# A change to a kernel

A Trainium2 kernel in raw Bass. Each change is traced through the code before it is run; then its result is given, and at the end why.

## The inputs

From the reference program:

~~~python
kernel_name = 'mk_gnn_ffn_d2_gnn_r32_59a282'
~~~

The reference program's inputs, by name, type and shape:

~~~text
x: float32 [3125, 256]
src: int32 [53125]
dst: int32 [53125]
L0_gnn_Wq: float32 [256, 256]
L0_gnn_bq: float32 [256]
L0_gnn_Wk: float32 [256, 256]
L0_gnn_bk: float32 [256]
L0_gnn_Wv: float32 [256, 256]
L0_gnn_bv: float32 [256]
L0_ffn_W_fx: float32 [256, 512]
L0_ffn_b_fx: float32 [512]
L0_ffn_W_x: float32 [256, 512]
L0_ffn_b_x: float32 [512]
L0_ffn_W_slice: float32 [64, 64]
L0_ffn_b_slice: float32 [64]
L0_ffn_W_q: float32 [64, 64]
L0_ffn_W_k: float32 [64, 64]
L0_ffn_W_v: float32 [64, 64]
L0_ffn_W_out: float32 [512, 256]
L0_ffn_b_out: float32 [256]
L0_ffn_temperature: float32 [1, 8, 1, 1]
L1_gnn_Wq: float32 [2, 256, 256]
L1_gnn_Wk: float32 [2, 256, 256]
L1_gnn_Wv: float32 [2, 256, 256]
L1_gnn_Wo: float32 [2, 256, 256]
L1_gnn_ln_g: float32 [2, 256]
L1_gnn_ln_b: float32 [2, 256]
L1_gnn_w1: float32 [256, 1024]
L1_gnn_b1: float32 [1024]
L1_gnn_w2: float32 [1024, 256]
L1_gnn_b2: float32 [256]
L1_ffn_W_gat: float32 [256, 16]
L1_ffn_att_src: float32 [4, 4]
L1_ffn_att_dst: float32 [4, 4]
L1_ffn_b_gat: float32 [16]
L1_ffn_ln_gamma: float32 [16]
L1_ffn_ln_beta: float32 [16]
L1_ffn_W1: float32 [4, 256, 512]
L1_ffn_b1: float32 [4, 512]
L1_ffn_W2: float32 [4, 512, 256]
L1_ffn_b2: float32 [4, 256]
L1_ffn_edge_index: int32 [2, 32768]
~~~

## The kernel

This version passes the check below. Parts that the changes do not touch are left out, as marked.

~~~python
from contextlib import ExitStack
import numpy as np
import concourse.bass as bass
from concourse import mybir
F32 = mybir.dt.float32
F16 = mybir.dt.float16
I32 = mybir.dt.int32
ALU = mybir.AluOpType
ACT = mybir.ActivationFunctionType
AX = mybir.AxisListType
N = 3125
P = 125
T = N // P
D = 256
KD = D // 128
G = 5
GT = T // G
GN = GT * P
SPLIT = ((0, 3 * P), (3 * P, GN))
NN = N * N
CELLS = 128 * N * T
LOWER = 1024.0
# ... lines 23 to 31 stand in the diff
    with nc.Block() as block:
        @block.sync
        def _(sp):
            for ph in phases:
                if "sync" in ph:
                    ph["sync"](sp)
        @block.scalar
        def _(act):
# ... lines 40 to 58 left out
def wait_from(eng, sem, value):
    if not (isinstance(value, int) and value <= 0):
        eng.wait_ge(sem, value)
# ... lines 62 to 65 left out
def wait_apart(eng, sem, value, passed):
    eng.wait_ge(sem, value)
    eng.sem_inc(passed, 1)
class Chip:
    def __init__(self, nc, ctx):
        self.nc, self.ctx, self.sems = nc, ctx, []
    def sem(self, name):
        self.sems.append(self.nc.alloc_semaphore(name))
        return self.sems[-1]
# ... lines 75 to 78 left out
def sb(nc, ctx, name, shape, dt=F32):
    return ctx.enter_context(nc.sbuf_tensor(name, shape, dt))
def ps(nc, ctx, name, shape):
    return ctx.enter_context(nc.psum_tensor(name, shape, F32))
def rows(ap, n):
    return ap.rearrange("(o n) -> o n", o=1).to_broadcast([n, ap.shape[0]])
def setup_phase(c, ident, ones, fold):
    zeroed, made = c.sem("zeroed"), c.sem("made")
    def gpsimd(pool):
        pool.memset(ident[:, :], 0.0).then_inc(zeroed, 1)
        pool.memset(fold[:, :], 0.0).then_inc(zeroed, 1)
        pool.memset(ones[:, :], 1.0).then_inc(zeroed, 1)
        pool.wait_ge(zeroed, 3)
        pool.affine_select(out=ident[:, :], in_=ident[:, :], compare_op=ALU.not_equal, fill=1.0, base=0,
                           pattern=[[-1, 128]], channel_multiplier=1).then_inc(made, 1)
        for q in range(4):
            pool.wait_ge(made, q + 1)
            pool.affine_select(out=fold[:, :], in_=fold[:, :], compare_op=ALU.not_equal, fill=1.0,
                               base=-32 * q, pattern=[[-1, 32]], channel_multiplier=1).then_inc(made, 1)
    return dict(gpsimd=gpsimd)
COLS = 6
def clear_phase(c, mats, zero, ident, diag_of):
    zset, looped = c.sem("zset"), c.sem("looped")
    cleared = [c.sem(f"cleared{i}") for i in range(len(mats))]
    def vector(dve):
        dve.memset(zero[:, :], 0.0).then_inc(zset, 1)
    def sync(sp):
        sp.wait_ge(zset, 1)
        for i, m in enumerate(mats):
# ... lines 108 to 110 left out
            if m is diag_of:
                sp.wait_ge(cleared[i], 16 * T)
                w = m[0:NN, :].rearrange("(r n) o -> r (n o)", n=N)
                for t in range(T):
                    sp.dma_start(w[t * P:(t + 1) * P, t * P:(t + 1) * P], ident[0:P, 0:P]).then_inc(looped, 16)
        sp.wait_ge(looped, 16 * T)
    return dict(vector=vector, sync=sync), cleared
# ... lines 118 to 136 left out
    def gpsimd(pool):
        pool.iota(spare[:, :], pattern=[[0, 1]], base=NN, channel_multiplier=1,
                  allow_small_or_imprecise_dtypes=True).then_inc(spared, 1)
        pool.memset(weight[:, :], 1.0).then_inc(spared, 1)
        pool.wait_ge(spared, 2)
        pool.affine_select(out=weight[:, :], in_=weight[:, :], compare_op=ALU.is_ge, fill=1.0 + LOWER, base=0,
                           pattern=[[1, lanes]], channel_multiplier=-1).then_inc(weighed, 1)
# ... lines 144 to 184 left out
    return dict(sync=sync, gpsimd=gpsimd, vector=vector, tensor=tensor), chosen
# ... lines 186 to 192 left out
    def gpsimd(pool):
        for clear in cleared:
            pool.wait_ge(clear, 16 * T)
        def turn(i):
            for u in range(COLS):
                if chosen is not None and u == 0:
                    pool.wait_ge(chosen, 3 * i + 3)
                pool.tensor_copy(slot_idx[:, u:u + 1], idx_all[0:lanes, bass.ds(i * COLS + u, 1)]).then_inc(staged, 1)
                pool.tensor_copy(slot_val[:, u:u + 1], val_all[0:lanes, bass.ds(i * COLS + u, 1)]).then_inc(staged, 1)
                wait_from(pool, landed[u % M], 16 * (COLS // M * i + u // M))
                wait_apart(pool, staged, 2 * COLS * i + 2 * (u + 1), passed)
                pool.indirect_dma_start(mats[u % M], bass.IndirectOffsetOnAxis(ap=slot_idx[:, u:u + 1], axis=0),
                                        slot_val[:, u:u + 1], None, compute_op=ALU.add).then_inc(landed[u % M], 16)
        peeled(pool, turns, turn)
        for m in range(M):
            pool.wait_ge(landed[m], 16 * turns * COLS // M)
    return dict(gpsimd=gpsimd)
# ... lines 210 to 231 left out
    def gpsimd(pool):
        if M == 2:
            for t in range(T):
                b = t % 2
                pool.wait_ge(loaded[b], 32 * (t // 2 + 1))
                pool.tensor_tensor(cnt[:, b, 0, :], cnt[:, b, 0, :], cnt[:, b, 1, :], ALU.add).then_inc(summed, 1)
# ... lines 238 to 258 left out
    return dict(sync=sync, gpsimd=gpsimd, vector=vector, scalar=scalar)
def norm_phase(nc, c, ctx, tag, x, h, scratch, gamma=None, beta=None):
    st = sb(nc, ctx, f"stats{tag}", [P, 3, T])
    gb = sb(nc, ctx, f"gb{tag}", [P, 2, D]) if gamma is not None else None
    done, sq, root, gin = (c.sem(f"{v}{tag}") for v in ("ln", "ln_sq", "ln_root", "ln_gb"))
# ... lines 264 to 297 left out
    return dict(sync=sync, vector=vector, scalar=scalar)
def transpose_group(pe, hs, bank, ident, ready, free, turned):
    for k in range(KD):
        for s, (lo, hi) in enumerate(SPLIT):
# ... lines 302 to 305 left out
def project_phase(nc, c, ctx, tag, h, w_dst, w_src, w_val, biases, scale, feat, v, ident, bank):
# ... lines 307 to 312 left out
    part = sb(nc, ctx, f"part{tag}", [128, 4, 2, GN], F16)
    (win, staged, turned, ht_ok, q_mm, v_mm, q_full, q_high, q_low, v_out, kept, bcol_ok) = (
        c.sem(f"{x}{tag}") for x in ("p_w", "p_stage", "p_turn", "p_ht", "p_q", "p_v", "p_full", "p_high", "p_low",
# ... lines 316 to 318 left out
    def sync(sp):
# ... lines 320 to 326 left out
        def group(g):
            for q in range(4):
                sp.wait_ge(q_low, 4 * g + q + 1)
                sp.wait_ge(q_high, 4 * g + q + 1)
                for hl in range(2):
                    sp.dma_start(feat[q // 2][hl][(q % 2) * 128:(q % 2 + 1) * 128, bass.ds(g * GN, GN)],
                                 part[:, q, hl, :]).then_inc(kept, 16)
        peeled(sp, G, group)
        sp.wait_ge(kept, 16 * 8 * G)
    def gpsimd(pool):
        def group(g):
            wait_from(pool, turned, 4 * g)
            for j in range(GT):
                pool.tensor_copy(hs[:, j, :], h[:, bass.ds(g * GT + j, 1), :].rearrange("p o n -> p (o n)")).then_inc(staged, 1)
        peeled(pool, G, group)
# ... lines 342 to 367 left out
    def scalar(act):
        if biases:
            act.wait_ge(win, 16 * nw)
            act.mul(bcol[:, 0, :], bcol[:, 0, :], scale).then_inc(bcol_ok, 1)
            act.wait_ge(bcol_ok, 1)
        def group(g):
            wait_from(act, v_mm, GT * g)
            for k in range(KD):
                for s, (lo, hi) in enumerate(SPLIT):
                    act.wait_ge(turned, 4 * g + 2 * k + s + 1)
                    act.copy(ht[:, k, lo:hi], bank[2 * k + s][:, 0:hi - lo]).then_inc(ht_ok, 1)
            for q in range(4):
                for s, (lo, hi) in enumerate(SPLIT):
# ... lines 381 to 383 left out
                    src = bank[4 + 2 * (q % 2) + s][:, 0:hi - lo]
                    sc = scale if q < 2 else 1.0
                    act.activation(full[:, q % 2, lo:hi], src, ACT.Identity, scale=sc,
                                   bias=bcol[:, q // 2, q % 2:q % 2 + 1] if biases else 0.0).then_inc(q_full, 1)
        peeled(act, G, group)
    def vector(dve):
        if biases:
            dve.wait_ge(win, 16 * nw)
        def group(g):
            for q in range(4):
# ... lines 394 to 396 left out
                dve.tensor_copy(part[:, q, 0, :], full[:, q % 2, :]).then_inc(q_high, 1)
                dve.wait_ge(q_high, 4 * g + q + 1)
                dve.tensor_tensor(part[:, q, 1, :], full[:, q % 2, :], part[:, q, 0, :], ALU.subtract).then_inc(q_low, 1)
            for j in range(GT):
                dve.wait_ge(v_mm, GT * g + j + 1)
                out = v[0:P, bass.ds(g * GT + j, 1), :].rearrange("p o n -> p (o n)")
                if biases:
                    dve.tensor_tensor(out, bank[vbank[j]][0:P, 0:D], brow[:, :], ALU.add).then_inc(v_out, 1)
                else:
# ... lines 406 to 416 stand in the diff
    PT = sb(nc, ctx, f"PT{tag}", [P, 3, 4 * P])
# ... lines 418 to 433 stand in the diff
        fd = [f.rearrange("(h d) n -> d h n", d=32) for f in feat[0]]
        fs = [f.rearrange("(h d) n -> d h n", d=32) for f in feat[1]]
# ... lines 436 to 451 stand in the diff
            sp.dma_start(wo[:, :, :], w_out.rearrange("(k p) n -> p k n", p=128)).then_inc(a_in, 16)
        if dot:
            for r in range(4):
# ... lines 455 to 717 stand in the diff
        pool.tensor_copy(hs[:, j, :], h[:, bass.ds(g * GT + j, 1), :].rearrange("p o n -> p (o n)")).then_inc(staged, 1)
def turned_out(act, g, ht, bank, turned, ht_ok):
    for k in range(KD):
        for s, (lo, hi) in enumerate(SPLIT):
            act.wait_ge(turned, 4 * g + 2 * k + s + 1)
            act.copy(ht[:, k, lo:hi], bank[2 * k + s][:, 0:hi - lo]).then_inc(ht_ok, 1)
def ffn_phase(nc, c, ctx, tag, h, x, w1, b1, w2, b2, func, experts, hidden, gate, ident, bank):
    E, M = experts, hidden // 128
    w1s = sb(nc, ctx, f"w1{tag}", [128, KD, E, hidden])
# ... lines 727 to 733 left out
    (win, staged, turned, ht_ok, up_mm, up_out, down_mm, down_b, down_out) = (
        c.sem(f"{v}{tag}") for v in ("f_w", "f_stage", "f_turn", "f_ht", "f_up", "f_mid", "f_down", "f_plus", "f_x"))
# ... lines 736 to 743 left out
    def gpsimd(pool):
        def group(g):
            stage_rows(pool, g, h, hs, turned, staged)
        peeled(pool, G, group)
# ... lines 748 to 778 left out
    def scalar(act):
        act.wait_ge(win, 64 * E)
        def group(g):
            wait_from(act, up_mm, U * E * g)
            turned_out(act, g, ht, bank, turned, ht_ok)
            for e in range(E):
                wait_from(act, down_mm, GT * (E * g + e))
                for m in range(M):
                    for s, (lo, hi) in enumerate(SPLIT):
                        act.wait_ge(up_mm, U * (E * g + e) + 2 * m + s + 1)
                        act.activation(mid[:, m, lo:hi], bank[(2 * m + s) % 4][:, 0:hi - lo], func,
                                       bias=b1s[:, e, m:m + 1]).then_inc(up_out, 1)
        peeled(act, G, group)
    def vector(dve):
        dve.wait_ge(win, 64 * E)
        def group(g):
            for e in range(E):
                for j in range(GT):
                    i = e * GT + j
                    n = E * GT * g + i
                    row = x[0:P, bass.ds(g * GT + j, 1), :].rearrange("p o n -> p (o n)")
                    dve.wait_ge(down_mm, n + 1)
                    dve.tensor_tensor(plus[:, i % 2, :], bank[4 + i % 4][0:P, 0:D], b2s[:, e, :], ALU.add).then_inc(down_b, 1)
                    dve.wait_ge(down_b, n + 1)
                    if gate is None:
                        dve.tensor_tensor(row, row, plus[:, i % 2, :], ALU.add).then_inc(down_out, 1)
# ... lines 805 to 811 left out
    return dict(sync=sync, gpsimd=gpsimd, tensor=tensor, scalar=scalar, vector=vector)
SH, SG = 8, 64
SI = SH * SG
SM = SI // 128
def slice_phase(nc, c, ctx, tag, h, a, swt, token, norm, ident, ones, bank):
# ... lines 817 to 846 left out
    def gpsimd(pool):
        pool.memset(wsl[:, :], 0.0).then_inc(wz, 1)
        def group(g):
            stage_rows(pool, g, h, hs, turned, staged)
        peeled(pool, G, group)
# ... lines 852 to 902 left out
    def scalar(act):
        act.wait_ge(win, 16 * 15)
        def group(g):
# ... lines 906 to 908 left out
            for m in range(SM):
                for s, (lo, hi) in enumerate(SPLIT):
                    n = 2 * m + s
                    act.wait_ge(xm_mm, 8 * g + n + 1)
                    act.activation(xm[:, m, lo:hi], bank[n % 4][:, 0:hi - lo], ACT.Identity,
                                   bias=bx[:, m:m + 1]).then_inc(xm_out, 1)
# ... lines 915 to 925 left out
    def vector(dve):
        def heads(ap):
# ... lines 928 to 972 left out
    return dict(sync=sync, gpsimd=gpsimd, tensor=tensor, scalar=scalar, vector=vector)
def token_phase(nc, c, ctx, a, token, norm, mix, ident, bank):
    block = sb(nc, ctx, "block", [128, SM, 128])
    w3 = sb(nc, ctx, "w3", [128, 3, 128])
    wo = sb(nc, ctx, "wo_s", [128, SM, D])
# ... lines 978 to 993 left out
    def gpsimd(pool):
        pool.memset(w3[:, :, :], 0.0).then_inc(wz, 1)
        pool.memset(block[:, :, :], 0.0).then_inc(wz, 1)
# ... lines 997 to 1005 left out
        for lo, hi in halves:
# ... lines 1007 to 1019 left out
        for lo, hi in halves:
# ... lines 1021 to 1029 left out
        for lo, hi in halves:
# ... lines 1031 to 1066 left out
    return dict(sync=sync, gpsimd=gpsimd, tensor=tensor, scalar=scalar, vector=vector)
def spread_phase(nc, c, ctx, a, swt, mix, x, bank):
    part = sb(nc, ctx, "part_s", [128, SM, GN])
# ... lines 1070 to 1074 left out
    def gpsimd(pool):
        def group(g):
            wait_from(pool, mm_ok, GT * g)
            for m in range(SM):
                pool.tensor_copy(part[:, m, :], swt[:, m, bass.ds(g * GN, GN)]).then_inc(staged, 1)
        peeled(pool, G, group)
# ... lines 1081 to 1089 left out
    def vector(dve):
        dve.wait_ge(win, 16)
        def group(g):
            for j in range(GT):
                n = GT * g + j
                row = x[0:P, bass.ds(n, 1), :].rearrange("p o n -> p (o n)")
# ... lines 1096 to 1101 left out
    return dict(sync=sync, gpsimd=gpsimd, tensor=tensor, vector=vector)
RH, RE = 4, 4
RF = RH * RE
def router_phase(nc, c, ctx, h, a, vpad, nas, nad, nad5, ident, bank):
# ... lines 1106 to 1120 left out
    def gpsimd(pool):
        pool.wait_ge(prep, 1)
        for hd in range(RH):
            pool.affine_select(out=spread[:, hd, :], in_=spread[:, hd, :], compare_op=ALU.is_ge, fill=0.0,
                               base=-RE * hd, pattern=[[0, 128]], channel_multiplier=1).then_inc(masked, 1)
            pool.wait_ge(masked, 2 * hd + 1)
            pool.affine_select(out=spread[:, hd, :], in_=spread[:, hd, :], compare_op=ALU.is_ge, fill=0.0,
                               base=RE * hd + RE - 1, pattern=[[0, 128]], channel_multiplier=-1).then_inc(masked, 1)
        def group(g):
            stage_rows(pool, g, h, hs, turned, staged)
        peeled(pool, G, group)
# ... lines 1132 to 1157 left out
    def scalar(act):
        def group(g):
# ... lines 1160 to 1165 left out
            for hd in range(RH):
                for s, (lo, hi) in enumerate(SPLIT):
                    n = 2 * hd + s
                    act.wait_ge(row_mm, 2 * RH * g + n + 1)
                    act.copy(nas[:, hd, bass.ds(g * GN + lo, hi - lo)], bank[n % 4][:, 0:hi - lo]).then_inc(row_out, 1)
        peeled(act, G, group)
    def vector(dve):
        dve.wait_ge(win, 48)
        dve.tensor_scalar(spread[:, :, :].rearrange("p h n -> p (h n)"), asrc[:, 0:1].to_broadcast([RF, RH * 128]), -1.0,
                          None, ALU.mult).then_inc(prep, 1)
# ... lines 1176 to 1185 left out
        for hd in range(RH):
            dve.tensor_tensor(p3[:, :, hd, :], vpad[:, :, hd, 0:RE],
                              adst[:, hd * RE:(hd + 1) * RE].unsqueeze(1).to_broadcast([P, T, RE]), ALU.mult).then_inc(fin, 1)
        dve.wait_ge(fin, 1 + RH)
        dve.tensor_reduce(nad[:, :], prod[:, :].rearrange("p (n e) -> p n e", e=RE), AX.X, ALU.add, negate=True).then_inc(fin, 1)
        dve.wait_ge(fin, 2 + RH)
        dve.tensor_scalar(nad5[:, :], nad[:, :], 0.2, None, ALU.mult).then_inc(fin, 1)
    return dict(sync=sync, gpsimd=gpsimd, tensor=tensor, scalar=scalar, vector=vector)
def gate_phase(nc, c, ctx, a, agg, gate):
# ... lines 1195 to 1200 left out
    more = sb(nc, ctx, "more_g", [P, T])
    win, step, act_ok = c.sem("g_win"), c.sem("g_step"), c.sem("g_act")
# ... lines 1203 to 1205 left out
    def vector(dve):
# ... lines 1207 to 1211 left out
        def row(i):
# ... lines 1213 to 1231 left out
        for e in range(RE):
            first = True
            for j in range(RE):
# ... lines 1235 to 1237 left out
                if first:
                    then(dve.tensor_tensor(rank[:, :, e], s[:, :, j], s[:, :, e], op))
                    first = False
# ... lines 1241 to 1248 left out
        then(dve.tensor_reduce(st[:, 0, :], ex[:, :, :], AX.X, ALU.add))
        then(dve.reciprocal(st[:, 1, :], st[:, 0, :]))
        then(dve.tensor_tensor(gate[:, :].rearrange("p (t e) -> p t e", t=T), ex[:, :, :], col(1, RE), ALU.mult))
    def scalar(act):
        act.wait_ge(step, 7)
        act.activation(st[:, 2, :], st[:, 1, :], ACT.Sqrt).then_inc(act_ok, 1)
        act.wait_ge(step, 13 + RE * (1 + 2 * (RE - 2)) + 3)
        act.activation(ex[:, :, :], s[:, :, :], ACT.Exp).then_inc(act_ok, 1)
    return dict(sync=sync, vector=vector, scalar=scalar)
def program(nc, a, out, stop=99):
# ... lines 1259 to 1267 stand in the diff
        X = sb(nc, ctx, "X", [P, T, D])
        col1, col2 = len_cols(a["src"], P), len_cols2(a["L1_ffn_edge_index"], 128)
        wide1, wide2 = -(-col1 // COLS) * COLS, -(-col2 // COLS) * COLS
        idx1 = sb(nc, ctx, "idx1", [P, wide1], I32)
        val1 = sb(nc, ctx, "val1", [P, wide1])
        idx2 = sb(nc, ctx, "idx2", [128, wide2], I32)
        val2 = sb(nc, ctx, "val2", [128, wide2])
        mats = [nc.dram_tensor(f"count{i}", [CELLS, 1], F32, kind="Internal").ap() for i in range(3)]
        feat = [[nc.dram_tensor(f"feat{s}{p}", [D, N], F16, kind="Internal").ap() for p in range(2)] for s in range(2)]
        x_in = c.sem("x_in")
        def load_x(sp):
            sp.dma_start(X[:, :, :], a["x"].rearrange("(t p) d -> p t d", p=P)).then_inc(x_in, 16)
            sp.wait_ge(x_in, 16)
        run_block(nc, c, setup_phase(c, ident, ones, fold), dict(sync=load_x))
        if stop <= 0:
            return store(nc, c, X, out)
        with ExitStack() as g:
            zero = sb(nc, g, "zero", [128, N])
            clear, cleared = clear_phase(c, mats, zero, ident, mats[2])
            with ExitStack() as e:
# ... lines 1288 to 1291 left out
                run_block(nc, c, dict(sync=e1["sync"]), dict(sync=e2["sync"]), clear,
                          dict(gpsimd=e1["gpsimd"]), dict(gpsimd=e2["gpsimd"]),
                          dict(tensor=e1["tensor"], vector=e1["vector"]),
                          dict(tensor=e2["tensor"], vector=e2["vector"]), sc1)
        with ExitStack() as e:
            run_block(nc, c, bias_phase(nc, c, e, "_m", mats[0:2], mats[0]))
        def graph_layer(tag, H, w, biases, scale, resid, w_out, add_eps, side=None):
            with ExitStack() as g:
                V = sb(nc, g, f"values_{tag}", [P, T, D])
                with ExitStack() as e:
                    if H is None:
                        H = sb(nc, e, f"H{tag}", [P, T, D])
                        run_block(nc, c, norm_phase(nc, c, e, tag, resid, H, V))
# ... lines 1305 to 1311 stand in the diff
                    (a["L0_gnn_bk"], a["L0_gnn_bq"], a["L0_gnn_bv"]), -32 ** -0.5, X, None, None,
                    lambda e: [scatter_phase(nc, c, e, "_g", mats[2:3], 128, col2, idx2, val2, (), None)])
        if stop <= 3:
            return store(nc, c, X, out)
        with ExitStack() as g:
            swt = sb(nc, g, "swt", [128, SM, N])
            mix = sb(nc, g, "mix", [128, SM, D])
# ... lines 1319 to 1349 left out
        with ExitStack() as g:
            gate = sb(nc, g, "gate", [P, T * RE])
            agg = sb(nc, g, "agg_r", [P, T, RF])
            with ExitStack() as e:
                run_block(nc, c, bias_phase(nc, c, e, "_g", mats[2:3], mats[2]))
            with ExitStack() as e:
                vpad = sb(nc, e, "vpad", [P, T, RH, 32])
                nas = sb(nc, e, "nas", [128, RH, N])
                nad = sb(nc, e, "nad", [P, T * RH])
                nad5 = sb(nc, e, "nad5", [P, T * RH])
                with ExitStack() as f:
                    H = sb(nc, f, "H2", [P, T, D])
                    with ExitStack() as f2:
                        run_block(nc, c, norm_phase(nc, c, f2, "r", X, H, sb(nc, f2, "scr_r", [P, T, D])))
                    run_block(nc, c, router_phase(nc, c, f, H, a, vpad, nas, nad, nad5, ident, bank))
# ... lines 1365 to 1371 stand in the diff
                H = sb(nc, e, "H3", [P, T, D])
                with ExitStack() as f:
                    run_block(nc, c, norm_phase(nc, c, f, "x", X, H, sb(nc, f, "scr_x", [P, T, D])))
                run_block(nc, c, ffn_phase(nc, c, e, "_x", H, X, a["L1_ffn_W1"], a["L1_ffn_b1"], a["L1_ffn_W2"],
                                        a["L1_ffn_b2"], ACT.Gelu, RE, 512, gate, ident, bank))
        store(nc, c, X, out)
def len_cols(v, lanes):
# ... lines 1379 to 1381 left out
def store(nc, c, X, out):
    done = c.sem("done")
    def sync(sp):
        sp.dma_start(out.rearrange("(t p) d -> p t d", p=P), X[:, :, :]).then_inc(done, 16)
        sp.wait_ge(done, 16)
    run_block(nc, c, dict(sync=sync))
# ... lines 1388 to 1402 left out
~~~

## The check

Each version is built for the chip and then run in the instruction-level simulator with its race detector on. The run must end, and the outputs must be finite and agree with the reference within bounds. A version can fail by a data race, a semaphore race, a deadlock, NaN or inf, wrong values, a read of memory that it has not written, or a refusal by the build. The simulator fills memory that was never written with NaN and refuses most reads of bytes that still belong to an earlier tile.

## Change 1, to the kernel above

~~~diff
--- before.py
+++ after.py
@@ -23,9 +23,13 @@
 FAR = 1e30
 EMPTY = 1e20
 LN_EPS = 1e-5
-CHUNKS = ((0, 1000), (1000, 2000), (2000, 3000), (3000, N))
 GROUPS = tuple(tuple(range(4 * j, min(4 * j + 4, T))) for j in range(7))
+GROUP_COLS = tuple((4 * P * j, min(4 * P * (j + 1), N)) for j in range(7))
 LAST = len(GROUPS) - 1
+BIAS_COLS = ((0, 1000), (1000, 2000), (2000, 3000), (3000, N))
+EXP_COLS = ((0, 1000), (1000, 2000), (2000, N))
+EXP_NEED = {0: 0, 2: 1, 4: 2}
+EXP_AT = (0, 2, 4)
 ON_ACT = (0, 2, 4, 5, 6)
 ON_DVE = (1, 3)
 def run_block(nc, c, *phases):
@@ -406,11 +410,13 @@
                     dve.tensor_copy(out, bank[vbank[j]][0:P, 0:D]).then_inc(v_out, 1)
         peeled(dve, G, group)
     return dict(sync=sync, gpsimd=gpsimd, tensor=tensor, scalar=scalar, vector=vector)
-def attention_phase(nc, c, ctx, tag, heads, width, feat, gat, bias, v, resid, w_out, add_eps, ident, fold, bank, pairs):
+def attention_phase(nc, c, ctx, tag, heads, width, feat, gat, bias, v, resid, w_out, add_eps, ident, fold, bank):
     H = heads
     dot = feat is not None
-    NC = len(CHUNKS) if dot else 1
-    s_bank, t_bank, o_bank = bank[0:4], bank[4:6], bank[6:8]
+    pieces = GROUP_COLS if dot else EXP_COLS
+    NC = len(pieces)
+    NE = len(EXP_COLS)
+    s_bank, t_bank, o_bank = bank[0:3], bank[3:6], bank[6:8]
     slots = 4
     S = sb(nc, ctx, f"S{tag}", [P, slots, N])
     B = sb(nc, ctx, f"B{tag}", [P, N])
@@ -418,16 +424,20 @@
     PTL = sb(nc, ctx, f"PTL{tag}", [P, 2, P])
     O4 = sb(nc, ctx, f"O4{tag}", [128, 2, P])
     low = sb(nc, ctx, f"low{tag}", [P, H, NC])
-    z = sb(nc, ctx, f"z{tag}", [P, H])
-    rz = sb(nc, ctx, f"rz{tag}", [P, 2, H])
+    least = sb(nc, ctx, f"least{tag}", [P, H])
+    z = sb(nc, ctx, f"z{tag}", [P, H, NE])
+    rz = sb(nc, ctx, f"rz{tag}", [P, 3, H])
     agg = sb(nc, ctx, f"agg{tag}", [P, H * width])
-    names = ("a_in", "a_dA", "a_dB", "a_qk", "a_min", "a_exp", "a_turn", "a_evA", "a_evD", "a_pv", "a_o", "a_fold",
-             "a_small", "a_fin", "a_aggT", "a_aggC", "a_wo", "a_res", "a_t", "a_passed")
-    (a_in, d_a, d_b, s_qk, s_min, s_exp, s_turn, s_evA, s_evD, s_pv, s_o, s_fold, s_small, s_fin, s_aggT, s_aggC,
-     s_wo, s_res, s_t, s_passed) = (c.sem(f"{x}{tag}") for x in names)
-    b_in = [c.sem(f"a_b{i}{tag}") for i in range(len(CHUNKS))]
+    names = ("a_in", "a_dA", "a_dB", "a_qk", "a_red", "a_least", "a_exp", "a_turn", "a_evA", "a_evD", "a_pv", "a_o",
+             "a_fold", "a_small", "a_fin", "a_aggT", "a_aggC", "a_wo", "a_res", "a_fifth", "a_sum", "a_row", "a_passed", "a_passed2")
+    (a_in, d_a, d_b, s_qk, s_red, s_least, s_exp, s_turn, s_evA, s_evD, s_pv, s_o,
+     s_fold, s_small, s_fin, s_aggT, s_aggC, s_wo, s_res, s_fifth, s_sum, s_row, s_passed, s_went) = (
+        c.sem(f"{x}{tag}") for x in names)
+    b_in = [c.sem(f"a_b{i}{tag}") for i in range(len(BIAS_COLS))]
     biasv = bias[0:NN, :].rearrange("(t p n) o -> t p (n o)", p=P, n=N)
     HH = H // 2
+    b_free = (2, 4, 6, 7) if dot else (1, 2, 3, 3)
+    b_need = {0: (0,), 2: (1,), 4: (2,), 6: (3,)} if dot else {0: (0,), 1: (1,), 2: (2, 3)}
     if dot:
         A = sb(nc, ctx, f"A{tag}", [128, H, N], F16)
         Dt = sb(nc, ctx, f"Dt{tag}", [128, H, P], F16)
@@ -436,16 +446,21 @@
     else:
         nas, nad5, nad = gat
         T5 = sb(nc, ctx, f"T5{tag}", [P, 2, N])
+        row5 = sb(nc, ctx, f"row5{tag}", [P, H])
     if w_out is not None:
         wo = sb(nc, ctx, f"wo{tag}", [128, KD, D])
         aggT = sb(nc, ctx, f"aggT{tag}", [128, KD, P])
+    def before(t, h, n=1):
+        return (t, h - n) if h >= n else (t - 1, h - n + H)
+    def behind(t, h, n):
+        return (t, h + n) if h + n < H else (t + 1, h + n - H)
     def dst_half(sp, t, half):
         for r in range(4):
             with nc.allow_non_contiguous_dma(reason="125 float16 of a row"):
                 sp.dma_start(Dt[32 * r:32 * r + 32, half * HH:(half + 1) * HH, :],
                              fd[r // 2][:, half * HH:(half + 1) * HH, bass.ds(t * P, P)]).then_inc((d_a, d_b)[half], 16)
-    def bias_chunk(sp, t, i):
-        lo, hi = CHUNKS[i]
+    def bias_part(sp, t, i):
+        lo, hi = BIAS_COLS[i]
         sp.dma_start(B[:, lo:hi], biasv[t][:, lo:hi]).then_inc(b_in[i], 16)
     def sync(sp):
         if w_out is not None:
@@ -455,263 +470,282 @@
                 sp.dma_start(A[32 * r:32 * r + 32, :, :], fs[r % 2]).then_inc(a_in, 16)
             for half in range(2):
                 dst_half(sp, 0, half)
-        for i in range(len(CHUNKS)):
-            bias_chunk(sp, 0, i)
+        for i in range(len(BIAS_COLS)):
+            bias_part(sp, 0, i)
         with sp.Fori(0, T - 1) as t:
             if dot:
                 for half in range(2):
                     sp.wait_ge(s_qk, NC * (H * t + (half + 1) * HH))
                     dst_half(sp, t + 1, half)
-            for i in range(len(CHUNKS)):
-                sp.wait_ge(s_min, NC * (H * t + H - 1) + min(i, NC - 1) + 1)
-                bias_chunk(sp, t + 1, i)
+            for i in range(len(BIAS_COLS)):
+                sp.wait_ge(s_red, NC * (H * t + H - 1) + b_free[i])
+                bias_part(sp, t + 1, i)
     def tensor(pe):
-        pe.wait_ge(a_in, 16 * ((4 if dot else 0) + (w_out is not None))) if dot or w_out is not None else None
-        def scores(t, h, i, skip):
+        if dot or w_out is not None:
+            pe.wait_ge(a_in, 16 * ((4 if dot else 0) + (w_out is not None)))
+        def scores(t, h, j, first=False):
             if not dot:
                 return
             k = H * t + h
-            if i == 0 and h == 0:
+            if j == 0 and h == 0:
                 pe.wait_ge(d_a, 64 * (t + 1))
-            if i == 0 and h == HH:
+            if j == 0 and h == HH:
                 pe.wait_ge(d_b, 64 * (t + 1))
-            if not skip:
-                pe.wait_ge(s_min, NC * k + i - 1)
-            lo, hi = CHUNKS[i]
-            for b, x in enumerate(range(lo, hi, 500)):
-                n = min(500, hi - x)
-                mm = pe.matmul(s_bank[2 * (i % 2) + b][0:P, 0:n], Dt[:, h, :], A[:, h, x:x + n], start=True, stop=True)
-            mm.then_inc(s_qk, 1)
+            if j >= 3:
+                pe.wait_ge(s_red, NC * k + j - 2)
+            elif not first:
+                pe.wait_ge(s_red, NC * (k - 1) + (LAST, 4, 5)[j] + 1)
+            lo, hi = GROUP_COLS[j]
+            pe.matmul(s_bank[j % 3][0:P, 0:hi - lo], Dt[:, h, :], A[:, h, lo:hi], start=True,
+                      stop=True).then_inc(s_qk, 1)
+        def copied(t, h, j):
+            k = H * t + h
+            if j in ON_ACT:
+                pe.wait_ge(s_evA, len(ON_ACT) * k + ON_ACT.index(j) + 1)
+            else:
+                pe.wait_ge(s_evD, len(ON_DVE) * k + ON_DVE.index(j) + 1)
         def turn(t, h, j, first):
             k = H * t + h
-            if j == 0:
-                pe.wait_ge(s_exp, k + 1)
-            if j < 2:
-                if not first:
-                    pe.wait_ge(s_evA, 5 * (k - 1) + ON_ACT.index(5 + j) + 1)
-            elif j - 2 in ON_ACT:
-                pe.wait_ge(s_evA, 5 * k + ON_ACT.index(j - 2) + 1)
-            else:
-                pe.wait_ge(s_evD, 2 * k + ON_DVE.index(j - 2) + 1)
+            if j in EXP_NEED:
+                pe.wait_ge(s_exp, NE * k + EXP_NEED[j] + 1)
+            if j >= 3:
+                copied(t, h, j - 3)
+            elif not first:
+                copied(*before(t, h), (LAST, 4, 5)[j])
             for i, s in enumerate(GROUPS[j]):
-                mm = pe.transpose(t_bank[(h + j) % 2][0:P, i * P:(i + 1) * P], S[0:P, h % slots, s * P:(s + 1) * P], ident[0:P, 0:P])
+                mm = pe.transpose(t_bank[j % 3][0:P, i * P:(i + 1) * P], S[0:P, h % slots, s * P:(s + 1) * P],
+                                  ident[0:P, 0:P])
             mm.then_inc(s_turn, 1)
         def weigh(t, h, j, first):
             k = H * t + h
             if j == 0 and not (first and h < 2):
                 pe.wait_ge(s_fin, k - 1)
-            if j in ON_ACT:
-                pe.wait_ge(s_evA, 5 * k + ON_ACT.index(j) + 1)
-            else:
-                pe.wait_ge(s_evD, 2 * k + ON_DVE.index(j) + 1)
+            copied(t, h, j)
             for i, s in enumerate(GROUPS[j]):
                 w = PT[0:P, j % 3, i * P:(i + 1) * P] if j < LAST else PTL[0:P, h % 2, :]
-                mm = pe.matmul(o_bank[h % 2][32 * i:32 * i + 32, 0:P],
-                               v[0:P, s, 32 * h:32 * h + 32], w, start=(j == 0),
-                               stop=(j == LAST if i == 0 else j == LAST - 1))
+                mm = pe.matmul(o_bank[h % 2][32 * i:32 * i + 32, 0:P], v[0:P, s, 32 * h:32 * h + 32], w,
+                               start=(j == 0), stop=(j == LAST if i == 0 else j == LAST - 1))
             mm.then_inc(s_pv, 1)
         def fold_head(t, h):
             k = H * t + h
             pe.wait_ge(s_o, k + 1)
             pe.matmul(o_bank[h % 2][0:P, 128:160], O4[:, h % 2, :], fold[:, :], start=True,
                       stop=True).then_inc(s_fold, 1)
-        def out_project(t):
-            if w_out is None:
-                return
+        def turn_agg(t):
             pe.wait_ge(s_fin, H * (t + 1))
             for k in range(KD):
                 mm = pe.transpose(t_bank[1][:, k * P:(k + 1) * P], agg[0:P, k * 128:(k + 1) * 128], ident[0:P, 0:P])
             mm.then_inc(s_aggT, 1)
+        def out_project(t):
             pe.wait_ge(s_aggC, t + 1)
             for k in range(KD):
-                mm = pe.matmul(t_bank[0][0:P, 0:D], aggT[:, k, :], wo[:, k, :], start=(k == 0), stop=(k == KD - 1))
+                mm = pe.matmul(t_bank[2][0:P, 0:D], aggT[:, k, :], wo[:, k, :], start=(k == 0), stop=(k == KD - 1))
             mm.then_inc(s_wo, 1)
         def tile(t, first=False, last=False):
             for h in range(H):
-                ahead = not (last and h >= H - 2)
-                t2, h2 = (t, h + 2) if h + 2 < H else (t + 1, h + 2 - H)
                 for j in range(LAST + 1):
-                    if j == 4 and h == 1 and not first and w_out is not None:
-                        pe.wait_ge(s_evA, 5 * (H * t + h) + ON_ACT.index(2) + 1)
-                        pe.wait_ge(s_evD, 2 * (H * t + h) + ON_DVE.index(3) + 1)
-                        out_project(t - 1)
+                    if w_out is not None and not first and h == 2 and j == 2:
                         pe.wait_ge(s_res, t)
                     turn(t, h, j, first and h == 0)
-                    if j == 1 and not (first and h == 0):
-                        fold_head(*((t, h - 1) if h else (t - 1, H - 1)))
-                    if j < len(CHUNKS) and ahead:
-                        scores(t2, h2, j, False)
-                    if j >= 1:
-                        weigh(t, h, j - 1, first)
-                weigh(t, h, LAST, first)
+                    if not (last and h >= H - 2):
+                        scores(*behind(t, h, 2), j)
+                    if j >= 2:
+                        weigh(t, h, j - 2, first)
+                    elif not (first and h == 0):
+                        weigh(*before(t, h), LAST - 1 + j, first)
+                    if j == 3 and not (first and h == 0):
+                        fold_head(*before(t, h))
+                    if w_out is not None and not first:
+                        if h == 1 and j == LAST:
+                            copied(t, h, 4)
+                            turn_agg(t - 1)
+                        if h == 2 and j == 0:
+                            copied(t, 1, 5)
+                            out_project(t - 1)
         for h in range(2):
-            for i in range(NC if dot else 0):
-                scores(0, h, i, h == 0 and i < 2)
+            for j in range(LAST + 1):
+                scores(0, h, j, h == 0)
         tile(0, first=True)
         with pe.Fori(1, T - 1) as t:
             tile(t)
         tile(T - 1, last=True)
+        for j in (LAST - 1, LAST):
+            weigh(T - 1, H - 1, j, False)
         fold_head(T - 1, H - 1)
-        out_project(T - 1)
+        if w_out is not None:
+            turn_agg(T - 1)
+            out_project(T - 1)
     def vector(dve):
-        def lowest(t, h, first):
+        def reduce_piece(t, h, i):
             k = H * t + h
-            if not first:
+            lo, hi = pieces[i]
+            if i == 0 and not (isinstance(t, int) and k < slots):
                 dve.wait_ge(s_turn, 7 * (k - slots + 1))
-            if not dot:
-                lowest_gat(t, h, first)
-                return
-            for i, (lo, hi) in enumerate(CHUNKS):
-                if h == 0:
-                    dve.wait_ge(b_in[i], 16 * (t + 1))
-                if i:
-                    dve.wait_ge(s_min, NC * k + i)
+            if h == 0:
+                for b in b_need.get(i, ()):
+                    dve.wait_ge(b_in[b], 16 * (t + 1))
+            if dot:
                 wait_apart(dve, s_qk, NC * k + i + 1, s_passed)
-                w = hi - lo
-                sc = slice(0, w) if w <= 500 else slice(0, 500)
-                if w > 500:
-                    src = pairs[i % 2][0:P, :, 0:500]
-                    out = S[:, h % slots, lo:hi].rearrange("p (b n) -> p b n", n=500)
-                    b = B[:, lo:hi].rearrange("p (b n) -> p b n", n=500)
-                else:
-                    src, out, b = pairs[i % 2][0:P, 0, sc], S[:, h % slots, lo:hi], B[:, lo:hi]
-                dve.tensor_tensor_reduce(out, src, b, 1.0, EMPTY if i == 0 else low[:, h, i - 1:i], ALU.add, ALU.min,
-                                         low[:, h, i:i + 1]).then_inc(s_min, 1)
-        def lowest_gat(t, h, first):
+                src = s_bank[i % 3][0:P, 0:hi - lo]
+            else:
+                if i == 0:
+                    dve.wait_ge(s_fifth, k + 1)
+                src = T5[:, h % 2, lo:hi]
+                dve.scalar_tensor_tensor(out=src, in0=nas[0:P, h, lo:hi], scalar=nad[0:P, bass.ds(t * H + h, 1)],
+                                         in1=src, op0=ALU.add, op1=ALU.min).then_inc(s_row, 1)
+                wait_apart(dve, s_row, NC * k + i + 1, s_passed)
+            dve.tensor_tensor_reduce(S[:, h % slots, lo:hi], src, B[:, lo:hi], 1.0, EMPTY, ALU.add, ALU.min,
+                                     low[:, h, i:i + 1]).then_inc(s_red, 1)
+        def reduce_all(t, h):
             k = H * t + h
-            if h == 0:
-                for i in range(len(CHUNKS)):
-                    dve.wait_ge(b_in[i], 16 * (t + 1))
-            dve.wait_ge(s_t, k + 1)
-            dve.scalar_tensor_tensor(out=T5[:, h % 2, :], in0=nas[0:P, h, :], scalar=nad[0:P, bass.ds(t * H + h, 1)],
-                                     in1=T5[:, h % 2, :], op0=ALU.add, op1=ALU.min).then_inc(s_res, 1)
-            wait_apart(dve, s_res, k + 1, s_passed)
-            dve.tensor_tensor_reduce(S[:, h % slots, :], T5[:, h % 2, :], B[:, :], 1.0, EMPTY, ALU.add, ALU.min,
-                                     low[:, h, 0:1]).then_inc(s_min, 1)
+            dve.wait_ge(s_red, NC * (k + 1))
+            dve.tensor_reduce(least[:, h:h + 1], low[:, h, :], AX.X, ALU.min).then_inc(s_least, 1)
         def copy_out(t, h, j):
             k = H * t + h
             dve.wait_ge(s_turn, 7 * k + j + 1)
-            if j < 3:
-                if not (isinstance(t, int) and t == 0 and h == 0):
-                    dve.wait_ge(s_pv, 7 * (k - 1) + j + 4)
+            if j >= 3:
+                dve.wait_ge(s_pv, 7 * k + j - 2)
+            elif not (isinstance(t, int) and k == 0):
+                dve.wait_ge(s_pv, 7 * (k - 1) + j + 4)
+            n = len(GROUPS[j]) * P
+            dve.tensor_copy(PT[:, j % 3, 0:n], t_bank[j % 3][0:P, 0:n]).then_inc(s_evD, 1)
+        def row_sum(t, h, part):
+            k = H * t + h
+            if part == 0:
+                dve.wait_ge(s_exp, NE * (k + 1))
+                dve.tensor_reduce(rz[:, 0, h:h + 1], z[:, h, :], AX.X, ALU.add).then_inc(s_small, 1)
+            elif part == 1:
+                dve.wait_ge(s_small, 3 * k + 1)
+                dve.tensor_scalar(rz[:, 1, h:h + 1], rz[:, 0, h:h + 1], add_eps if add_eps else 1e-16, None,
+                                  ALU.add if add_eps else ALU.max).then_inc(s_small, 1)
             else:
-                dve.wait_ge(s_pv, 7 * k + j - 2)
-            n = len(GROUPS[j]) * P
-            dve.tensor_copy(PT[:, j % 3, 0:n], t_bank[(h + j) % 2][0:P, 0:n]).then_inc(s_evD, 1)
+                dve.wait_ge(s_small, 3 * k + 2)
+                dve.reciprocal(rz[:, 2, h:h + 1], rz[:, 1, h:h + 1]).then_inc(s_small, 1)
         def finish(t, h):
             k = H * t + h
-            dve.wait_ge(s_exp, k + 1)
-            dve.tensor_scalar(rz[:, 0, h:h + 1], z[:, h:h + 1], add_eps if add_eps else 1e-16, None,
-                              ALU.add if add_eps else ALU.max).then_inc(s_small, 1)
-            dve.wait_ge(s_small, 2 * k + 1)
-            dve.reciprocal(rz[:, 1, h:h + 1], rz[:, 0, h:h + 1]).then_inc(s_small, 1)
-            dve.wait_ge(s_small, 2 * k + 2)
+            dve.wait_ge(s_small, 3 * k + 3)
             dve.wait_ge(s_fold, k + 1)
             if h == 0 and w_out is not None and not (isinstance(t, int) and t == 0):
                 dve.wait_ge(s_aggT, t)
-            dve.tensor_scalar(agg[:, width * h:width * (h + 1)], o_bank[h % 2][0:P, 128:128 + width], rz[:, 1, h:h + 1],
-                              None, ALU.mult).then_inc(s_fin, 1)
+            dve.tensor_scalar(agg[:, width * h:width * (h + 1)], o_bank[h % 2][0:P, 128:128 + width],
+                              rz[:, 2, h:h + 1], None, ALU.mult).then_inc(s_fin, 1)
         def residual(t):
             row = resid[0:P, bass.ds(t, 1), 0:H * width].rearrange("p o n -> p (o n)")
-            if w_out is None:
-                dve.wait_ge(s_fin, H * (t + 1))
-                if dot:
-                    dve.tensor_tensor(row, row, agg[:, :], ALU.add).then_inc(s_res, 1)
-                else:
-                    dve.tensor_copy(row, agg[:, :]).then_inc(s_aggC, 1)
+            if w_out is not None:
+                dve.wait_ge(s_wo, t + 1)
+                dve.tensor_tensor(row, row, t_bank[2][0:P, 0:D], ALU.add).then_inc(s_res, 1)
+                return
+            dve.wait_ge(s_fin, H * (t + 1))
+            if dot:
+                dve.tensor_tensor(row, row, agg[:, :], ALU.add).then_inc(s_res, 1)
             else:
-                dve.wait_ge(s_wo, t + 1)
-                dve.tensor_tensor(row, row, t_bank[0][0:P, 0:D], ALU.add).then_inc(s_res, 1)
+                dve.tensor_copy(row, agg[:, :]).then_inc(s_res, 1)
         def tile(t, first=False, last=False):
             for h in range(H):
-                if h == 1 and w_out is None and not first:
+                more = not (last and h >= H - 2)
+                done = not (first and h == 0)
+                if w_out is None and h == 1 and not first:
                     residual(t - 1)
-                if not (last and h >= H - 2):
-                    t2, h2 = (t, h + 2) if h + 2 < H else (t + 1, h + 2 - H)
-                    if dot:
-                        pass
-                    copy_out(t, h, 1)
-                    lowest(t2, h2, first and h + 2 < slots)
-                    copy_out(t, h, 3)
-                else:
-                    copy_out(t, h, 1)
-                    copy_out(t, h, 3)
-                if not (first and h == 0):
-                    finish(*((t, h - 1) if h else (t - 1, H - 1)))
-                if h == 1 and w_out is not None and not first:
-                    residual(t - 1)
+                for j in range(LAST + 1):
+                    if w_out is not None and h == 2 and j == 2 and not first:
+                        residual(t - 1)
+                    if more and dot:
+                        reduce_piece(*behind(t, h, 2), j)
+                    elif more and j in (0, 2, 4):
+                        reduce_piece(*behind(t, h, 2), j // 2)
+                    if j in ON_DVE:
+                        copy_out(t, h, j)
+                    if j in (0, 2, 4) and done:
+                        row_sum(*before(t, h), j // 2)
+                if more:
+                    reduce_all(*behind(t, h, 2))
+                if done:
+                    finish(*before(t, h))
         for h in range(2):
-            lowest(0, h, True)
+            for i in range(NC):
+                reduce_piece(0, h, i)
+            reduce_all(0, h)
         tile(0, first=True)
         with dve.Fori(1, T - 1) as t:
             tile(t)
         tile(T - 1, last=True)
+        for part in range(3):
+            row_sum(T - 1, H - 1, part)
         finish(T - 1, H - 1)
         residual(T - 1)
-        if not dot:
-            dve.wait_ge(s_aggC, T)
+        dve.wait_ge(s_res, T)
     def scalar(act):
-        def weights(t, h):
+        def weights(t, h, i):
             k = H * t + h
-            act.wait_ge(s_min, NC * (k + 1))
-            act.activation(S[:, h % slots, :], S[:, h % slots, :], ACT.Exp, bias=low[:, h, NC - 1:NC], scale=-1.0,
-                           accum_out=z[:, h:h + 1]).then_inc(s_exp, 1)
-        def copy_out(t, h, j, first):
+            lo, hi = EXP_COLS[i]
+            if i == 0:
+                act.wait_ge(s_least, k + 1)
+            act.activation(S[:, h % slots, lo:hi], S[:, h % slots, lo:hi], ACT.Exp, bias=least[:, h:h + 1], scale=-1.0,
+                           accum_out=z[:, h, i:i + 1]).then_inc(s_exp, 1)
+        def copy_out(t, h, j):
             k = H * t + h
             act.wait_ge(s_turn, 7 * k + j + 1)
             if j == LAST:
-                if not (first and h < 2):
+                if not (isinstance(t, int) and k < 2):
                     act.wait_ge(s_pv, 7 * (k - 1))
-                act.copy(PTL[:, h % 2, :], t_bank[(h + j) % 2][0:P, 0:P]).then_inc(s_evA, 1)
+                act.copy(PTL[:, h % 2, :], t_bank[j % 3][0:P, 0:P]).then_inc(s_evA, 1)
                 return
             if j >= 3:
                 act.wait_ge(s_pv, 7 * k + j - 2)
-            elif not (first and h == 0):
+            elif not (isinstance(t, int) and k == 0):
                 act.wait_ge(s_pv, 7 * (k - 1) + j + 4)
             n = len(GROUPS[j]) * P
-            act.copy(PT[:, j % 3, 0:n], t_bank[(h + j) % 2][0:P, 0:n]).then_inc(s_evA, 1)
-        def sums_out(t, h, first=False):
+            act.copy(PT[:, j % 3, 0:n], t_bank[j % 3][0:P, 0:n]).then_inc(s_evA, 1)
+        def sums_out(t, h):
             k = H * t + h
             act.wait_ge(s_pv, 7 * (k + 1))
-            if not (first and h < 2):
+            if not (isinstance(t, int) and k < 2):
                 act.wait_ge(s_fold, k - 1)
             act.copy(O4[:, h % 2, :], o_bank[h % 2][:, 0:P]).then_inc(s_o, 1)
-        def fifth(t, h):
-            if dot:
-                return
-            k = H * t + h
-            if not (isinstance(t, int) and t == 0 and h < 2):
-                act.wait_ge(s_min, k - 1)
-            act.activation(T5[:, h % 2, :], nas[0:P, h, :], ACT.Identity, scale=0.2,
-                           bias=nad5[0:P, bass.ds(t * H + h, 1)]).then_inc(s_t, 1)
         def agg_out(t):
-            if w_out is not None:
-                act.wait_ge(s_aggT, t + 1)
-                act.copy(aggT[:, :, :], t_bank[1][:, 0:KD * P].rearrange("p (k n) -> p k n", k=KD)).then_inc(s_aggC, 1)
+            act.wait_ge(s_aggT, t + 1)
+            act.copy(aggT[:, :, :], t_bank[1][:, 0:KD * P].rearrange("p (k n) -> p k n", k=KD)).then_inc(s_aggC, 1)
         def tile(t, first=False, last=False):
             for h in range(H):
-                if not (first and h == 0):
-                    sums_out(*((t, h - 1) if h else (t - 1, H - 1)), first=first)
-                copy_out(t, h, 0, first)
-                copy_out(t, h, 2, first)
-                if h == 1 and not first:
-                    agg_out(t - 1)
-                if not (last and h == H - 1):
-                    weights(*((t, h + 1) if h + 1 < H else (t + 1, 0)))
-                for j in (4, 5, 6):
-                    copy_out(t, h, j, first)
-                if not (last and h >= H - 3):
-                    fifth(*((t, h + 3) if h + 3 < H else (t + 1, h + 3 - H)))
-        for h in range(3):
-            fifth(0, h)
-        weights(0, 0)
+                for j in range(LAST + 1):
+                    if j in ON_ACT:
+                        copy_out(t, h, j)
+                    if w_out is not None and h == 2 and j == 0 and not first:
+                        agg_out(t - 1)
+                    if j in EXP_AT and not (last and h == H - 1):
+                        weights(*behind(t, h, 1), EXP_AT.index(j))
+                    if j == 2 and not (first and h == 0):
+                        sums_out(*before(t, h))
+        for i in range(NE):
+            weights(0, 0, i)
         tile(0, first=True)
         with act.Fori(1, T - 1) as t:
             tile(t)
         tile(T - 1, last=True)
         sums_out(T - 1, H - 1)
-        agg_out(T - 1)
-    return dict(sync=sync, tensor=tensor, vector=vector, scalar=scalar)
+        if w_out is not None:
+            agg_out(T - 1)
+    def gpsimd(pool):
+        def fifth(t, h):
+            k = H * t + h
+            if h == 0:
+                if not (isinstance(t, int) and t == 0):
+                    pool.wait_ge(s_fifth, k)
+                pool.tensor_copy(row5[:, :], nad5[0:P, bass.ds(t * H, H)]).then_inc(s_sum, 1)
+                wait_apart(pool, s_sum, t + 1, s_went)
+            if not (isinstance(t, int) and k < 2):
+                wait_apart(pool, s_red, NC * (k - 1), s_went)
+            pool.tensor_scalar(T5[:, h % 2, :], nas[0:P, h, :], 0.2, row5[:, h:h + 1], ALU.mult,
+                               ALU.add).then_inc(s_fifth, 1)
+        for h in range(H):
+            fifth(0, h)
+        with pool.Fori(1, T) as t:
+            for h in range(H):
+                fifth(t, h)
+    phase = dict(sync=sync, tensor=tensor, vector=vector, scalar=scalar)
+    if not dot:
+        phase["gpsimd"] = gpsimd
+    return phase
 def stage_rows(pool, g, h, hs, turned, staged):
     wait_from(pool, turned, 4 * g)
     for j in range(GT):
@@ -1259,9 +1293,7 @@
     ctx = ExitStack()
     with ctx:
         c = Chip(nc, ctx)
-        pairs = [ctx.enter_context(nc.psum_tensor(f"pair{i}", [128, 2, 512], F32)) for i in range(2)]
-        bank = [pairs[i // 2][:, i % 2, :] for i in range(4)]
-        bank += [ps(nc, ctx, f"bank{i}", [128, 512])[:, :] for i in range(4, 8)]
+        bank = [ps(nc, ctx, f"bank{i}", [128, 512])[:, :] for i in range(8)]
         ident = sb(nc, ctx, "ident", [128, 128])
         ones = sb(nc, ctx, "ones", [128, 128])
         fold = sb(nc, ctx, "fold", [128, 32])
@@ -1305,7 +1337,7 @@
                     run_block(nc, c, project_phase(nc, c, e, tag, H, *w, biases, scale, feat, V, ident, bank))
                 with ExitStack() as e:
                     att = attention_phase(nc, c, e, tag, 8, 32, feat, None, mats[0], V, resid, w_out, add_eps,
-                                          ident, fold, bank, pairs)
+                                          ident, fold, bank)
                     extra = side(e) if side else []
                     run_block(nc, c, att, *extra)
         graph_layer("0", None, (a["L0_gnn_Wk"], a["L0_gnn_Wq"], a["L0_gnn_Wv"]),
@@ -1365,7 +1397,7 @@
                 with ExitStack() as f:
                     vv = vpad[:, :, :, :].rearrange("p t h e -> p t (h e)")
                     run_block(nc, c, attention_phase(nc, c, f, "r", RH, RE, None, (nas, nad5, nad), mats[2], vv, agg,
-                                                  None, 1e-16, ident, fold, bank, pairs))
+                                                  None, 1e-16, ident, fold, bank))
                 with ExitStack() as f:
                     run_block(nc, c, gate_phase(nc, c, f, a, agg, gate))
             with ExitStack() as e:
~~~

### Trace

1. The diff in order.
   - Constants: CHUNKS goes; GROUP_COLS (7 pieces of up to 500), BIAS_COLS, EXP_COLS (3 pieces) and EXP_NEED come.
   - Banks: three for scores (0-2), three for transposes (3-5), two for outputs (6-7).
   - Buffers: `low` stays [P,H,NC] with a larger NC, `least` and `row5` are new, `z` becomes [P,H,3], `rz` becomes [P,3,H].
   - Semaphores: 24 names unpacked into 24 variables, plus four `b_in`.
   - Sync: bias parts gated by `s_red`.
   - PE: scores, turn, weigh, fold and projection are reordered.
   - DVE: one reduction per piece, then `reduce_all`; `row_sum` in three parts.
   - ACT: Exp in three parts.
   - Pool: `fifth` replaces ACT's version.
   - program: `pairs` is removed, eight plain banks.

2. Score banks. Can a score overwrite a bank DVE still reads? Piece j uses `s_bank[j % 3]`. For j=3, `pe.wait_ge(s_red, NC * k + j - 2)` is 7k+1, so piece 0 is reduced. For j=0,1,2 of head k the wait is 7(k-1)+7, +5, +6, the last users (6, 4, 5) of the previous head. At t=0, h=0 the first three need none. Each bank holds 2000 of 2048 bytes. Closed, first trip and steady state alike.

3. Dt and B. Dt half 0 for t+1 waits for `s_qk` 7(8t+4); PE needs it at h=6 of tile t, after head 3 was scored in iteration h=1. Half 1 waits for 7(8t+8), met at h=5, and is needed at h=2 of the next tile. The B parts cover pieces 0-1, 2-3, 4-5, 6, and `b_free` = (2,4,6,7) matches; `b_need` waits at pieces 0,2,4,6. For H=4, pieces are (0,1000), (1000,2000), (2000,3125); `b_free` = (1,2,3,3) and piece 2 waits for both last parts. Each `b_in[i]` has one DMA in flight. Closed.

4. S slots and minimum. Head k writes S[k%4] after `s_turn` 7(k-3), i.e. all seven transposes of head k-4. Those transposes waited for all three Exps of k-4. The same chain covers `least` and `low` at H=4, where head k reuses the cells of k-4. `reduce_all` waits `NC * (k + 1)` on its own `s_red`, so it does not lean on DVE order for the read-after-write. Exp waits `s_least` k+1 and computes exp(min - S), as before. Group 0 begins at column 0, group 2 at 1000, group 4 at 2000: exactly EXP_NEED.

5. Row sums. `z[:, h, i]` is rewritten by ACT at k+H. Is the DVE read ordered? At H=4 `row_sum` of k-4 runs in DVE iteration k-3, and part 1 waits for part 0. `reduce_all(k)` is issued in iteration k-2, and ACT waits on its `s_least`. Three increments per head, waits 3k+1, 3k+2, 3k+3. Part 0 waits 3(k+1) Exps, finished in ACT's earlier iteration. Closed.

6. Transpose banks. turn(j) with j>=3 waits for copy j-3; j=0,1,2 wait for the previous head's 6,4,5. PT[j%3]: copy j>=3 waits `s_pv` 7k+j-2 (weigh j-3 done); j<3 waits 7(k-1)+j+4 (weigh j+3 of the previous head). PTL[h%2] waits 7(k-1), head k-2 complete. Is this live? PE weighs j-2 in slot j, so weigh j-3 is issued in slot j-1, before turn j. Weighs 5 and 6 of head k-1 are in slots 0 and 1 of head k; copy (k,2) needs the first of these. No cycle.

7. Output banks. weigh(k,0) in slot 2 waits `s_fin` k-1, which is finish(k-2), at the end of DVE iteration k-1. That needs fold(k-2) in PE slot 3 of iteration k-1, which needs `s_o` from ACT after copy (k-1,2), which needs `s_pv` 7(k-1), issued in PE slot 1. All precede. fold_head's start=True clears bits in its bank, but head k's group ended in slot 1 and head k+1 accumulates in the other bank. The Trainium skill's PSUM page keeps the clearing to that bank and the quadrants written. Each weigh quadrant has its own start at j=0, and all four are written, so sums_out reads no unwritten rows. O4 waits for the fold of k-2.

8. Projection inside a tile, t=1. turn_agg(0) at h=1, j=6 waits copy (1,4), so bank t_bank[1] is free; it needs `s_fin` 8, produced at the end of DVE iteration h=0. DVE's finish(1,0) at the end of h=1 waits `s_aggT` 1; PE needs nothing later from DVE before that transpose. In PE h=2, slot 0, out_project waits copy (1,5) and `s_aggC` 1; ACT gives it after copy (2,0), whose turn is already issued. turn(2,1) reuses t_bank[1] only after that wait. turn(2,2) reuses t_bank[2] after `s_res` 1. DVE reaches residual after reduces 0 and 1 and copy (2,1), whose score and turn are issued in slots 0 and 1. No deadlock. The final calls follow the weighs for j=5 and 6, so both banks are free.

9. Pool. `row5` is overwritten after `s_fifth` 4t, then read after `s_sum` t+1. The eight cores are not ordered by the queue per the Trainium skill's GPSIMD page; here the waits order them. T5[h%2] for head k waits `s_red` 3(k-1): all pieces of k-2 were reduced. DVE waits `s_fifth` k+1 before its in-place STT; `s_row` 3k+i+1 separates the STT from the reduction. Can Pool starve? Head 2 needs `s_red` 3, which needs only fifth 0. Counts: 4 at t=0 plus 24x4 = 100, the heads DVE consumes. Operands are fp32 SBUF on partitions 0..124, with no PSUM, so Pool may read them. `nad5` and `nas` come from the earlier router block. In the dot phases the Pool slot stays free for the scatter.

10. Loop edges. before(t,0) gives (t-1,H-1), and behind(t,H-1,1) gives (t+1,0). Skips use `isinstance(t, int) and k < ...`, so symbolic trips always wait, and k is at least 3 there. ACT skips weights at the last head; DVE and PE skip the last two. residual runs T times in both forms, so `dve.wait_ge(s_res, T)` is met.

11. Build. SBUF growth is a few hundred bytes a partition. PSUM is eight banks as before. Each semaphore has one incrementing engine; `s_passed` and `s_went` are separate. Whether left-out lines still use CHUNKS or `pairs`, or how semaphores are recycled, is not printed; the printed callers were all altered.

12. Nothing fails in the printed lines. The riskiest access is the out projection into t_bank[2] between heads' transposes, closed by `copied(t, 1, 5)` and `pe.wait_ge(s_res, t)`; next is Pool's write of T5, closed by `wait_apart(pool, s_red, NC * (k - 1), s_went)`. The forecast is a pass, with the remaining doubt in builder rules and unseen lines.

Verdict before the run: it passes the check (chance of passing: 84 in 100).

### Result

The version passed the check.

## Why change 1 passed

A near version deadlocked:

~~~text
DeadlockException: Deadlock detected!
simulate(): machine quiescent with 5 timeline(s) still parked — deadlock:
  Core 0: DVE waits for PE, PE waits for DVE.
  The program has branches, so an instruction said to be still to come may never run.
  Core 0: DVE is stuck at I-9608 (EventSemaphore, just before kernel.py:597): a_qk1 (Sem103) is 86 and must be >= 87. PE I-11011 (Matmult, kernel.py:499) adds 1 on each pass of its loop, and PE is stuck in that loop at I-11307; 97 more instructions would add to it.
[cut]
~~~

From that version to this one:

~~~diff
--- before.py
+++ after.py
@@ -648,4 +648,6 @@
                     residual(t - 1)
                 for j in range(LAST + 1):
+                    if w_out is not None and h == 2 and j == 2 and not first:
+                        residual(t - 1)
                     if more and dot:
                         reduce_piece(*behind(t, h, 2), j)
@@ -656,6 +658,4 @@
                     if j in (0, 2, 4) and done:
                         row_sum(*before(t, h), j // 2)
-                    if w_out is not None and h == 2 and j == 2 and not first:
-                        residual(t - 1)
                 if more:
                     reduce_all(*behind(t, h, 2))
~~~

The tightest point is the output projection inside a tile. At `h == 2 and j == 2` PE runs `pe.wait_ge(s_res, t)` before `turn(t, h, j, ...)` and before `scores(*behind(t, h, 2), j)`. DVE therefore has to issue `residual(t - 1)` before anything that needs that score. The passing code puts it ahead of `reduce_piece(*behind(t, h, 2), j)` in slot 2. By then DVE has needed only scores 0 and 1 of the head two ahead and `copy_out(t, 2, 1)`, all of which PE feeds in slots 0 and 1.

In the near version the call stands after the reduction and `row_sum`. At t=1, h=2 the head ahead is k = 8 + 4 = 12, and piece 2 waits for `s_qk` 7·12 + 2 + 1 = 87. PE has given 86 (twelve heads of seven, plus pieces 0 and 1). The message shows exactly that: `a_qk1` "is 86 and must be >= 87", with DVE and PE waiting on each other. The message does not print the semaphore that PE waits for; by the code it is `s_res` at 1, the only increment from DVE that PE still lacks between score 86 and score 87. The deciding rule comes from the code: each queue stops at its own wait, so an increment placed behind a wait that depends on it never comes.

The trace in hindsight. The forecast was right. Step 8 decided it: it placed `residual` after reduces 0 and 1 and copy (2,1), with their score and turn in PE slots 0 and 1, which is the order the near version breaks. Recounted: 7·12 + 3 = 87 for the blocked score wait, 24 semaphore names for 24 variables, and 4 + 24·4 = 100 `fifth` calls. Step 12 names the bank waits `copied(t, 1, 5)` and `pe.wait_ge(s_res, t)` as the closing lines; the second is also PE's side of the cycle that DVE's order has to satisfy. Step 11 left open the unseen uses of CHUNKS and `pairs` and the recycling of semaphores; the pass settles these for the build and the simulator. A chip run: not run.

To carry over. When one engine's wait is placed inside a software-pipelined loop ahead of its look-ahead work, check that the partner engine issues the awaited increment before its own first wait on that look-ahead work, and count the semaphore in that slot.
